# A change to a kernel

A Trainium2 kernel in raw Bass. Each change is traced through the code before it is run; then its result is given, and at the end why.

## The inputs

From the reference program:

~~~python
kernel_name = 'mk_decoder_postln_d4_seqx_r4_2b7e84'
~~~

The reference program's inputs, by name, type and shape:

~~~text
x: float32 [4, 512, 512]
ctx_512: float32 [4, 512, 128]
L0_attn_slope_rate: float32 [16, 1, 1]
L0_attn_W_qkvu: float32 [2048, 512]
L0_attn_W_out: float32 [512, 512]
L0_ffn_gate_w: float32 [512, 8]
L0_ffn_up_w: float32 [512, 2048]
L0_ffn_down_w: float32 [2048, 512]
L0_ffn_expert_weight: float32 [512, 512]
L0_ffn_ln_gamma: float32 [512]
L0_ffn_ln_beta: float32 [512]
L1_attn_qkv_w: float32 [16, 48]
L1_attn_conv_w0: float32 [8, 1, 3, 3]
L1_attn_conv_b0: float32 [8]
L1_attn_conv_w1: float32 [8, 1, 3, 3]
L1_attn_conv_b1: float32 [8]
L1_attn_proj_w: float32 [16, 16]
L1_attn_proj_b: float32 [16]
L1_attn_ln_w: float32 [16]
L1_attn_ln_b: float32 [16]
L1_xattn_Wq: float32 [128, 128]
L1_xattn_Wk: float32 [128, 128]
L1_xattn_gamma_raw: float32 []
L1_ffn_w_gate: float32 [2048, 512]
L1_ffn_w_up: float32 [2048, 512]
L1_ffn_w_down: float32 [512, 2048]
L2_attn_WQ_w: float32 [512, 512]
L2_attn_WQ_b: float32 [512]
L2_attn_WK_w: float32 [512, 512]
L2_attn_WK_b: float32 [512]
L2_attn_WV_w: float32 [512, 512]
L2_attn_WV_b: float32 [512]
L2_attn_WO_w: float32 [512, 512]
L2_attn_WO_b: float32 [512]
L2_xattn_Wq: float32 [512, 512]
L2_xattn_Wkv_expand: float32 [1024, 128]
L2_xattn_Wout: float32 [512, 512]
L2_ffn_gate_weight: float32 [64, 512]
L2_ffn_w_gate: float32 [64, 512, 192]
L2_ffn_w_up: float32 [64, 512, 192]
L2_ffn_w_down: float32 [64, 192, 512]
L3_attn_Wq: float32 [512, 512]
L3_attn_bq: float32 [512]
L3_attn_Wk: float32 [512, 512]
L3_attn_bk: float32 [512]
L3_attn_Wv: float32 [512, 512]
L3_attn_bv: float32 [512]
L3_attn_Wc: float32 [512, 512]
L3_attn_bc: float32 [512]
L3_xattn_W_k: float32 [128, 128]
L3_xattn_b_k: float32 [128]
L3_xattn_ln_gamma: float32 [512]
L3_xattn_ln_beta: float32 [512]
L3_ffn_w1: float32 [2048, 512]
L3_ffn_b1: float32 [2048]
L3_ffn_w2: float32 [512, 2048]
L3_ffn_b2: float32 [512]
~~~

## The kernel

This version passes the check below. Parts that the changes do not touch are left out, as marked.

~~~python
import numpy as np
import concourse.bass as bass
from concourse import mybir
F32 = mybir.dt.float32
BF16 = mybir.dt.bfloat16
F32R = mybir.dt.float32r
U32 = mybir.dt.uint32
I32 = mybir.dt.int32
ALU = mybir.AluOpType
ACT = mybir.ActivationFunctionType
AX = mybir.AxisListType
P = 128
NT = 16
# ... lines 14 to 19 left out
NX = 6
LAYERS = 11
class Engine:
    def __init__(self, nc, name, queue, counted):
        self.nc, self.name, self.queue, self.counted = nc, name, queue, counted
        self.sems, self.met, self.stage, self.n = {}, {}, None, 0
    def begin(self, stage):
        self.stage, self.n = stage, 0
        self.sems[stage] = self.nc.alloc_semaphore(f"{stage}_{self.name}_done")
    def done(self, *key):
        self.n += 1
        for kk in ((), key):
            self.counted[self.name, self.stage, kk] = self.n
        return self.sems[self.stage], 1
# ... lines 34 to 38 left out
    def wait_ge(self, other, *key, stage=None):
        if key and type(key[-1]) is int and key[-1] < 0:
            return
        at = other.value(key, stage or other.stage)
        if at is None:
            assert not key or self.counted.get("first"), (self.name, other.name, key, stage)
            return
        sem, n = at
        if self.met.get(sem.name, 0) < n:
            self.met[sem.name] = n
            self.queue.wait_ge(sem, n)
    def settle(self):
        if self.n:
            sem = self.sems[self.stage]
            if self.met.get(sem.name, 0) < self.n:
                self.met[sem.name] = self.n
                self.queue.wait_ge(sem, self.n)
class Transfers:
    def __init__(self, nc, n, counted):
        self.sems = [nc.alloc_semaphore(f"dma{i}_landed") for i in range(n)]
        self.name, self.counted, self.n, self.stage = "dma", counted, 0, None
# ... lines 60 to 62 left out
    def start(self, by, out, in_, *key, **kw):
        i, turn = self.n % len(self.sems), self.n // len(self.sems)
        self.n += 1
        if turn:
            if by.met.get(self.sems[i].name, 0) < 16 * turn:
                by.met[self.sems[i].name] = 16 * turn
                by.queue.wait_ge(self.sems[i], 16 * turn)
        by.queue.dma_start(out, in_, **kw).then_inc(self.sems[i], 16)
        self.counted["dma", self.stage, key] = i, 16 * turn + 16
class Banks:
    def __init__(self, k, aps):
        self.k, self.aps, self.n, self.by, self.at = k, aps, 0, [()] * len(aps), {}
    def take(self, *key, by):
        i = self.n % len(self.aps)
        self.n += 1
        for engine, *what in self.by[i]:
            self.k.pe.wait_ge(engine, *what)
        self.by[i], self.at[key] = by, i
        return self.aps[i]
    def of(self, *key):
        return self.aps[self.at[key]]
# ... lines 84 to 93 left out
class K:
    def __init__(self, nc, ins, out, counted):
        self.nc, self.ins, self.out = nc, ins, out
# ... lines 97 to 100 left out
        self.sp = Engine(nc, "sp", nc.sync, counted)
        self.dma = Transfers(nc, 24, counted)
        self.W = 51800
        self.arena_at = (nc.sbuf_base + 31) // 32 * 32
        self.arena = nc.alloc_sbuf_tensor("arena", [P, self.W], F32)
        self.ps = nc.alloc_psum_tensor("ps", [P, 8, 512], F32)
        self.off = 0
        self.nr = 0
        self.stages = []
    def alloc(self, shape, dt=F32):
        n = int(np.prod(shape))
        words = (n + 1) // 2 if dt == BF16 else n
        o = self.off = (self.off + 7) // 8 * 8
        self.off += words
        assert self.off <= self.W, f"sbuf {self.off}"
        return self.view(o, shape, dt)
    def shaped(self, a, shape):
        if len(shape) > 1:
            names = "abcde"[:len(shape)]
            kw = {names[i]: shape[i] for i in range(1, len(shape))}
            a = a.rearrange(f"p ({' '.join(names)}) -> p {' '.join(names)}", **kw)
        return a
    def view(self, o, shape, dt=F32):
        n = int(np.prod(shape))
        a = self.arena[:, o:o + (n if dt != BF16 else n // 2)]
        return self.shaped(a.bitcast(dt) if dt != F32 else a, shape)
    def rview(self, o, shape):
        n = int(np.prod(shape))
        self.nr = self.nr + 1
        a = self.nc.alloc_sbuf_tensor_at(f"r{self.nr}", [P, n], F32R, offset=self.arena_at + 4 * o)[:, :]
        return self.shaped(a, shape)
    def ralloc(self, shape):
        self.alloc(shape)
        return self.rview(self.off - int(np.prod(shape)), shape)
    def bank(self, i, n=1):
        return self.ps[:, i:i + n, :]
    def banks(self, first, n, width=1):
# ... lines 138 to 156 stand in the diff
        return self.nc.tensor.matmul(out, lhsT, rhs, start=start, stop=stop, skip_group_check=True)
    def tr(self, out, in_):
        ident = self.idb if in_.dtype == BF16 else self.idf
        n = in_.shape[0]
        return self.nc.tensor.transpose(out, in_, ident[0:n, 0:n])
    def start(self):
        nc, dma, sp, dve, pool = self.nc, self.dma, self.sp, self.dve, self.pool
        self.X = self.alloc([NT, D])
        self.idf = self.alloc([P])
        self.idb = self.alloc([P], BF16)
        self.mq = self.alloc([P], BF16)
        self.mk = self.alloc([P], BF16)
        self.nhalf = self.alloc([32])
        self.st = self.alloc([4, 8])
        self.mv = self.alloc([4, 4])
        self.zb = [self.alloc([D]) for _ in range(4)]
        self.thr = self.alloc([NT])
        self.bsc = self.alloc([8])
        self.mex, self.mrow = self.alloc([2, 3]), self.alloc([2])
        self.base = self.off
        for e in (self.pe, self.act, dve, pool):
            e.begin("start")
        dma.stage = "start"
        self.stages.append("start")
        tmp = self.view(self.base, [3, P])
        dma.start(sp, self.idf, self.ins["c_ident"], "ident")
        dma.start(sp, tmp, self.ins["c_masks"], "masks")
        self.load_x(0)
        dve.wait_ge(dma, "masks")
        nc.vector.tensor_copy(self.idb, tmp[:, 0, :]).then_inc(*dve.done("idb"))
        nc.vector.tensor_copy(self.mq, tmp[:, 1, :]).then_inc(*dve.done("mq"))
        nc.vector.tensor_copy(self.mk, tmp[:, 2, :]).then_inc(*dve.done("mk"))
        nc.gpsimd.memset(self.nhalf, -0.5).then_inc(*pool.done("nhalf"))
    def load_x(self, b):
        self.dma.start(self.sp, self.X[:, 4 * b:4 * b + 4, :], self.ins["x"][b].rearrange("(t p) d -> p t d", p=P), "x", b)
    def norm_stats(self, i):
        nc, dve, n = self.nc, self.dve, i % 4
        dve.wait_ge(dve, "z", i)
        nc.vector.bn_stats(self.st[:, n, 0:6], self.zb[n]).then_inc(*dve.done("bn", i))
        dve.wait_ge(dve, "bn", i)
        nc.vector.bn_aggr(self.mv[:, n, 0:2], self.st[:, n, 0:6]).then_inc(*dve.done("var", i))
    def norm_rstd(self, i):
        nc, dve, pool, n = self.nc, self.dve, self.pool, i % 4
        pool.wait_ge(dve, "var", i)
        nc.gpsimd.tensor_scalar(self.mv[:, n, 2:3], self.mv[:, n, 1:2], 1e-5, 1.0, ALU.add, ALU.mult).then_inc(
            *pool.done("vareps", i))
        pool.wait_ge(pool, "vareps", i)
        nc.gpsimd.tensor_tensor(self.mv[:, n, 3:4], self.mv[:, n, 2:3], self.nhalf[:, 0:1], ALU.pow).then_inc(
            *pool.done("rstd", i))
    def norm_x(self, i):
        nc, dve, pool, n = self.nc, self.dve, self.pool, i % 4
        dve.wait_ge(pool, "rstd", i)
        nc.vector.tensor_scalar(self.X[:, i % NT, :], self.zb[n], self.mv[:, n, 0:1], self.mv[:, n, 3:4],
                                ALU.subtract, ALU.mult).then_inc(*dve.done("x", i))
    def norm(self, i, last=NT - 1):
# ... lines 212 to 231 left out
    pe, act, dve, dma = k.pe, k.act, k.dve, k.dma
# ... lines 233 to 283 left out
    for _ in range(steps):
# ... lines 285 to 291 left out
    sp, dve, dma = k.sp, k.dve, k.dma
# ... lines 293 to 316 left out
def bits_dve(k, ring):
    nc, dve, dma = k.nc, k.dve, k.dma
    for n in range(3):
# ... lines 320 to 335 left out
        for c in range(16):
# ... lines 337 to 345 left out
            nc.vector.tensor_scalar(o, w, MAGIC, None, ALU.subtract).then_inc(*dve.done("bits", g))
            yield
def l0_attn(k):
    nc, ins, pe, act, dve, pool, sp, dma = k.nc, k.ins, k.pe, k.act, k.dve, k.pool, k.sp, k.dma
    k.stage("l0attn")
    k.off = k.base
# ... lines 352 to 355 left out
    R, S4, OB = k.banks(0, 3), k.banks(3, 4), k.banks(7, 1)
    XT, QT, KT = ([k.alloc([4, P]) for _ in range(2)] for _ in range(3))
# ... lines 358 to 570 left out
def split3(k, key, parts, x, res):
# ... lines 572 to 574 left out
    nc.vector.tensor_tensor(res, x, parts[0], ALU.subtract).then_inc(*dve.done(*key, "r1"))
# ... lines 576 to 578 left out
    nc.vector.tensor_tensor(res, res, parts[1], ALU.subtract).then_inc(*dve.done(*key, "r2"))
    dve.wait_ge(dve, *key, "r2")
    nc.vector.tensor_copy(parts[2], res).then_inc(*dve.done(*key))
def l0_xattn(k):
    nc, ins, pe, act, dve, pool, sp, dma = k.nc, k.ins, k.pe, k.act, k.dve, k.pool, k.sp, k.dma
    k.stage("l0xattn")
    k.off = k.base
# ... lines 586 to 604 left out
        for t4 in range(4):
# ... lines 606 to 650 left out
        for what, i, j in order():
# ... lines 652 to 703 left out
        for what, i, j in order():
# ... lines 705 to 733 left out
    def vector():
        former = -1, 0
        for what, i, j in order():
# ... lines 737 to 761 left out
            elif what == "back":
# ... lines 763 to 768 left out
                dst = oa[i % 2][:, 256 * j:256 * j + 256].rearrange("p (v g d) -> p v g d", g=4, d=16)
                nc.vector.tensor_tensor(dst, b4[:, :, :, 0:16], r.to_broadcast([P, 4, 4, 16]), ALU.mult).then_inc(*dve.done("oa", i, j))
            elif what == "over":
                dve.wait_ge(dve, "oa", i, 1)
                dve.wait_ge(dve, "x", i - 4)
                nc.vector.tensor_tensor(k.zb[i % 4], k.X[:, i, :], oa[i % 2], ALU.add).then_inc(*dve.done("z", i))
                k.norm(i)
    def gpsimd():
# ... lines 777 to 785 left out
        for what, i, j in order():
            if what == "prep":
# ... lines 788 to 793 left out
                for dst, src in ((2, 0), (3, 1), (5, 0)):
                    nc.gpsimd.tensor_copy(kv[:, :, dst, :], kv[:, :, src, :]).then_inc(*pool.done("kparts", i, j))
            elif what == "qsplit":
# ... lines 797 to 804 left out
                nc.gpsimd.tensor_tensor(res, sc, part[0], ALU.subtract).then_inc(*pool.done("qr1", i))
# ... lines 806 to 810 left out
                nc.gpsimd.tensor_tensor(res, res, part[2], ALU.subtract).then_inc(*pool.done("qr2", i))
# ... lines 812 to 814 left out
            elif what == "over":
                k.norm_rstd(i)
# ... lines 817 to 821 left out
def l0_ffn(k):
# ... lines 823 to 835 stand in the diff
        for t4 in range(4):
            yield "xt", t4
        for n in range(64 + 2):
# ... lines 839 to 848 stand in the diff
            yield "ticks", 4
# ... lines 850 to 855 stand in the diff
        yield "ticks", 400
    def loads():
# ... lines 858 to 861 left out
        dma.start(sp, WG, rows(ins["L0_ffn_gate_w"]), "wg")
# ... lines 863 to 868 stand in the diff
                k.turn(n, R, act)
# ... lines 870 to 877 left out
            elif what == "down":
                b, m = divmod(n, 16)
                pe.wait_ge(act, "hsq", n)
                pe.wait_ge(dma, "w2", m // 4)
                for t4 in range(4):
# ... lines 883 to 888 stand in the diff
                xt = XT[n // 4 % 2][:, :, n % 4 * P:n % 4 * P + P]
# ... lines 890 to 899 left out
    def scalar():
        for what, n in order():
# ... lines 902 to 907 left out
            elif what == "up":
                act.wait_ge(pe, "h", n)
                if n >= 4:
                    act.wait_ge(pe, "yd", n - 4, 3)
                nc.scalar.activation(HT[n % 4], H.of("h", n), ACT.Relu).then_inc(*act.done("h", n))
                act.wait_ge(act, "h", n)
                nc.scalar.activation(HT[n % 4], HT[n % 4], ACT.Square).then_inc(*act.done("hsq", n))
            elif what == "ticks":
                advance(k.thr_parts[1], n)
            elif what == "gate":
# ... lines 918 to 920 left out
                nc.scalar.activation(ES[n % 4], R.of("e", n), ACT.Copy, scale=sm[:, n, 8:9]).then_inc(*act.done("e", n))
    def vector():
        for what, n in order():
            if what == "finish":
                dve.wait_ge(pe, "yd", n // 4 * 16 + 15, n % 4)
                dve.wait_ge(act, "e", n)
                dve.wait_ge(dve, "z", n - 3)
                nc.vector.tensor_tensor(YS[n % 3], YB[n % 4], ES[n % 4], ALU.add).then_inc(*dve.done("y", n))
                dve.wait_ge(dve, "y", n)
# ... lines 930 to 942 stand in the diff
            elif what == "gate":
                dve.wait_ge(pe, "g", n)
                nc.vector.max(sm[:, n, 0:8], R.of("g", n)[:, 0:8]).then_inc(*dve.done("top8", n))
                dve.wait_ge(dve, "top8", n)
                nc.vector.tensor_tensor(sm[:, n, 8:9], sm[:, n, 0:1], sm[:, n, 1:2], ALU.add).then_inc(*dve.done("scale", n))
    def gpsimd():
        for what, n in order():
            if what == "finish":
                pool.wait_ge(dve, "yvar", n)
                nc.gpsimd.tensor_scalar(sm[:, n, 18:19], sm[:, n, 17:18], 1e-5, 1.0, ALU.add, ALU.mult).then_inc(
                    *pool.done("yvareps", n))
# ... lines 954 to 965 stand in the diff
    vector()
# ... lines 967 to 981 stand in the diff
    PR = [k.alloc([4096]) for _ in range(2)]
# ... lines 983 to 986 left out
    assert k.off <= k.W
    k.off = mark
    TN = k.alloc([16, 16, 32])
# ... lines 990 to 996 stand in the diff
    BD1 = BD[:, 1, 192:256].rearrange("p (x c) -> p x c", c=8)
    XV = XT.rearrange("p k (l r) -> p (k l) r", l=4)
# ... lines 999 to 1001 left out
    def order():
        yield "front", 0
        for n in range(NJ + 2):
# ... lines 1005 to 1010 left out
            if n < NJ:
                yield "soft", n
# ... lines 1013 to 1022 left out
    def wait_a2(engine, n):
        c = a2(n) - 2
# ... lines 1025 to 1035 stand in the diff
        for p8 in (0, 2, 1, 3, 4, 6, 5, 7):
            sset, lh, b2 = p8 // 4, p8 // 2 % 2, p8 % 2
            bb = 2 * sset + b2
            for c4 in range(4):
                src = TN[16 * p8:16 * p8 + 16].rearrange("p (t c) r x -> p c t (r x)", c=4)[:, c4]
# ... lines 1041 to 1055 stand in the diff
            if what == "front" and n < 8:
                for t2 in range(2):
                    for c2 in range(2):
                        r = R.take("q", n, t2, c2, by=((act, "l", n, t2, c2),))
                        for c in range(2):
                            l = XT[:, 2 * c2 + c, (2 * n + t2) * P:(2 * n + t2) * P + P]
                            k.mm(r[:, 256 * c:256 * c + 256], l, BD[:, 0, :], True, False)
                            t = k.mm(r[:, 256 * c + 192:256 * c + 256], ONE[0:1], BR[0:1, 0], False, True)
                        t.then_inc(*pe.done("q", n, t2, c2))
            elif what == "front":
                sset, c = (n - 8) // 4, (n - 8) % 4
                def col(il):
                    return XT[:, c, group(sset, il) * P:group(sset, il) * P + P]
                for i2 in range(4):
                    r = R.take("q", n, i2, by=((act, "qkv", n, i2),))
                    for j in range(2):
                        t = k.mm(r[:, 192 * j:192 * j + 192], col(2 * i2 + j), BD[:, 1, 0:192], True, True)
                    t.then_inc(*pe.done("q", n, i2))
                r = R.take("l", n, by=((act, "l", n),))
                for il in range(8):
                    o = r[:, 64 * il:64 * il + 64]
                    k.mm(o, ONE[0:1], BR[0:1, 1], True, False)
                    for j in range(3):
                        if 0 <= il + j - 1 < 8:
                            last = j == 2 or il == 7 and j == 1
# ... lines 1081 to 1100 left out
        for s, rl in skew(16, LAGS):
            if s == 0:
                r = RB.take("r", rl, by=((dve, "tn", rl),))
                c0 = 512 * (rl // 4) + rl % 4
                c1 = c0 + 509
                for h in range(2):
                    o = r[:, 0, 256 * h:256 * h + 256]
                    k.mm(o, YT1[:, h, c0:c1:4], BP[:, 0, :], True, False)
                    k.mm(o, YT2[:, h, c0:c1:4], BP[:, 1, :], False, False)
                    k.mm(o, ONE[0:1], LB[0:1, 0, 256 * h:256 * h + 256], False, True)
                for c in range(4):
# ... lines 1112 to 1120 stand in the diff
                act.wait_ge(pool, "av", n - 3)
                act.wait_ge(dve, "av", n - 3)
# ... lines 1123 to 1173 left out
        for s, rl in skew(16, LAGS):
            if s == 0:
                act.wait_ge(pe, "r", rl)
                act.wait_ge(dve, "yss", rl - 4)
                nc.scalar.activation(Z[rl % 4], RB.of("r", rl)[:, 0, :], ACT.Square).then_inc(*act.done("ysq", rl))
            elif s == 1:
# ... lines 1180 to 1192 stand in the diff
        wv = BD[:, 1, 0:192].rearrange("p (x c) -> p x c", c=24)[:, :, 16:24]
        for j in range(3):
            nc.vector.tensor_tensor(BV[:, j].rearrange("p (x c) -> p x c", c=8), wv,
                                    CW[:, 1, j].unsqueeze(1).to_broadcast([P, 8, 8]), ALU.mult).then_inc(*dve.done())
        wv = BD[:, 0, 0:192].rearrange("p (x c) -> p x c", c=24)[:, :, 16:24]
        l0 = BD[:, 0, 192:256].rearrange("p (x c) -> p x c", c=8)
        nc.vector.tensor_tensor(l0, wv, CW[:, 0, 1].unsqueeze(1).to_broadcast([P, 8, 8]), ALU.mult).then_inc(*dve.done())
        nc.vector.tensor_tensor(BD1[:, 0:7], wv[:, 0:7], CW[:, 0, 0].unsqueeze(1).to_broadcast([P, 7, 8]), ALU.mult).then_inc(*dve.done())
        dve.settle()
        nc.vector.tensor_tensor(l0[:, 1:8], l0[:, 1:8], BD1[:, 0:7], ALU.add).then_inc(*dve.done())
        dve.settle()
# ... lines 1204 to 1211 stand in the diff
            nc.vector.tensor_reduce(mean, w, AX.X, ALU.add).then_inc(*dve.done())
            dve.settle()
            nc.vector.tensor_scalar(mean, mean, 1.0 / 16, None, ALU.mult).then_inc(*dve.done())
            dve.settle()
# ... lines 1216 to 1224 stand in the diff
                dve.wait_ge(dve, "asum", n - 2)
                pv, q = PR[n % 2].rearrange("p (w i j c) -> p w i j c", w=8, i=8, j=8), Q[n % 3]
# ... lines 1227 to 1229 left out
            elif what == "soft":
# ... lines 1231 to 1240 left out
                nc.vector.tensor_tensor(sf, sf, m.unsqueeze(2).to_broadcast([P, 64, 8]), ALU.subtract).then_inc(*dve.done("centred", n))
# ... lines 1242 to 1247 left out
            elif what == "over":
# ... lines 1249 to 1257 left out
                nc.vector.tensor_reduce(AP, PR[n % 2].rearrange("p (s c) -> p s c", c=8), AX.X, ALU.add).then_inc(*dve.done("asum", n))
                dve.wait_ge(dve, "asum", n)
# ... lines 1260 to 1266 stand in the diff
            y, z, m = Y[rl % 4], Z[rl % 4], sm[rl % 4]
            y3, z3 = y.rearrange("p (x c) -> p x c", c=16), z.rearrange("p (x c) -> p x c", c=16)
            if s == 1:
                dve.wait_ge(act, "ysq", rl)
                dve.wait_ge(dve, "yn", rl - 4)
                nc.vector.tensor_reduce(m[:, 0, :], z3, AX.X, ALU.add).then_inc(*dve.done("yss", rl))
                dve.wait_ge(dve, "yss", rl)
                nc.vector.tensor_scalar(m[:, 0, :], m[:, 0, :], 1.0 / 16, 1e-5, ALU.mult, ALU.add).then_inc(*dve.done("yvar", rl))
            elif s == 2:
# ... lines 1276 to 1287 left out
                nc.vector.tensor_tensor(y3, RB.of("r", rl)[:, 0, :].rearrange("p (x c) -> p x c", c=16),
                                        m[:, 3, :].unsqueeze(2).to_broadcast([P, 32, 16]), ALU.mult).then_inc(*dve.done("yn", rl))
            elif s == 3:
                dve.wait_ge(pool, "yb", rl)
                nc.vector.tensor_tensor(TN[:, :, rl, :].rearrange("p c x -> p x c"), RB.of("r", rl)[:, 1, :].rearrange(
                    "p (x c) -> p x c", c=16), y3, ALU.add).then_inc(*dve.done("tn", rl))
        for i in range(NT):
            for lh in range(2):
                for c4 in range(4):
                    dve.wait_ge(dma, "out", i // 4, lh, c4)
            dve.wait_ge(dve, "x", i - 4)
# ... lines 1299 to 1304 stand in the diff
                pool.wait_ge(act, "l", n)
# ... lines 1306 to 1317 left out
            elif what == "lepe":
# ... lines 1319 to 1323 left out
                    nc.gpsimd.tensor_tensor(o, le, aa, ALU.add).then_inc(*pool.done("a2", n))
# ... lines 1325 to 1331 stand in the diff
                pool.wait_ge(dve, "yn", rl)
                nc.gpsimd.tensor_tensor(y, y, LB[:, 1, :], ALU.mult).then_inc(*pool.done("yg", rl))
                pool.wait_ge(pool, "yg", rl)
                nc.gpsimd.tensor_tensor(y, y, LB[:, 2, :], ALU.add).then_inc(*pool.done("yb", rl))
        for i in range(NT):
            k.norm_rstd(i)
# ... lines 1338 to 1342 left out
def bit_weights(k):
    k.WG, k.WU, k.WD = k.alloc([4, 2048], BF16), k.alloc([4, 2048], BF16), k.alloc([16, 512], BF16)
    k.HM = k.alloc([P])
    k.bitoff = k.off
def l1_xattn(k):
    nc, ins, pe, act, dve, pool, sp, dma = k.nc, k.ins, k.pe, k.act, k.dve, k.pool, k.sp, k.dma
    k.stage("l1xattn")
    k.off = k.base
    R = k.banks(0, 8)
    bit_weights(k)
    CT, W, gr = k.alloc([4, 512]), k.alloc([2, P]), k.alloc([4])
# ... lines 1354 to 1374 left out
    def tensor():
        for what, i in order():
            if what == "sims":
                pe.wait_ge(dma, "ct")
                pe.wait_ge(dma, "w")
                for j in range(2):
                    r = R.take("qk", i, j, by=((act, "qk", i, j),))
                    k.mm(r, W[:, j, :], CT[:, i, :], True, True).then_inc(*pe.done("qk", i, j))
# ... lines 1383 to 1396 left out
        for what, i in order():
# ... lines 1398 to 1423 left out
        for what, i in order():
# ... lines 1425 to 1444 left out
        for what, i in order():
# ... lines 1446 to 1456 left out
def l1_ffn(k):
    nc, ins, pe, act, dve, pool, sp, dma = k.nc, k.ins, k.pe, k.act, k.dve, k.pool, k.sp, k.dma
    k.stage("l1ffn")
    k.off = k.bitoff
    R = k.banks(0, 8)
    XQ = [k.alloc([512]) for _ in range(2)]
    XB = [k.alloc([512], BF16) for _ in range(2)]
    XT = [k.alloc([4, P], BF16) for _ in range(2)]
    IM = [k.alloc([2048]) for _ in range(2)]
    IT = k.alloc([16, P])
    HA, HB = ([k.alloc([2048]) for _ in range(2)] for _ in range(2))
    YB = [k.alloc([2048], BF16) for _ in range(2)]
    YT = [k.alloc([16, P], BF16) for _ in range(2)]
    SG = [k.alloc([512]) for _ in range(3)]
    sm = k.alloc([NT, 12])
# ... lines 1472 to 1474 left out
    early = k.W - 4104
# ... lines 1476 to 1487 left out
    def butterfly(f, i, lv, op):
        src, dst = (HA, HB) if lv % 2 == 0 else (HB, HA)
# ... lines 1490 to 1492 left out
    def tensor():
        for what, i in order("hadamard down up turn"):
# ... lines 1495 to 1521 left out
            elif what == "down":
                pe.wait_ge(act, "yb", i)
# ... lines 1524 to 1533 left out
    def scalar():
        for what, i in order("hadamard scale down up clip up2 turn quant"):
# ... lines 1536 to 1540 left out
            elif what in ("up", "up2"):
                for c in (0, 1) if what == "up" else (2, 3):
# ... lines 1543 to 1546 left out
                    nc.scalar.activation(SG[n % 3], R.of("g", i, c), ACT.Silu, scale=sm[:, i, 2:3]).then_inc(*act.done("g", i, c))
            elif what == "hadamard":
# ... lines 1549 to 1552 left out
                for c in range(4):
                    act.wait_ge(pe, "ha", i, c)
                    act.wait_ge(act, "yb", i - 2)
# ... lines 1556 to 1562 left out
            elif what == "clip":
                act.wait_ge(dve, "clip", i)
                act.wait_ge(pe, "yt", i - 2, 1) if i >= 2 else None
                nc.scalar.activation(YB[i % 2], HA[i % 2], ACT.Identity, bias=MG[:, 1:2]).then_inc(*act.done("yb", i))
# ... lines 1567 to 1577 left out
    def vector():
        for what, i in order("quant stats hadamard clip down up"):
# ... lines 1580 to 1601 left out
            elif what == "hadamard":
# ... lines 1603 to 1605 left out
                butterfly(nc.vector.tensor_tensor, i, 0, ALU.subtract).then_inc(*dve.done("b0", i))
                dve.wait_ge(dve, "b0", i)
                butterfly(nc.vector.tensor_tensor, i, 1, ALU.add).then_inc(*dve.done("b1", i))
                butterfly(nc.vector.tensor_tensor, i, 1, ALU.subtract).then_inc(*dve.done("b1", i))
# ... lines 1610 to 1633 left out
    def gpsimd():
# ... lines 1635 to 1637 left out
        for what, i in order("hadamard down"):
            if what == "hadamard":
                pool.wait_ge(dve, "b1", i)
                butterfly(nc.gpsimd.tensor_tensor, i, 2, ALU.add).then_inc(*pool.done("b2", i))
                butterfly(nc.gpsimd.tensor_tensor, i, 2, ALU.subtract).then_inc(*pool.done("b2", i))
                pool.wait_ge(pool, "b2", i)
                butterfly(nc.gpsimd.tensor_tensor, i, 3, ALU.add).then_inc(*pool.done("b3", i))
                butterfly(nc.gpsimd.tensor_tensor, i, 3, ALU.subtract).then_inc(*pool.done("b3", i))
# ... lines 1646 to 1669 left out
    sp, dve, dma = k.sp, k.dve, k.dma
# ... lines 1671 to 1691 left out
def ternary_dve(k, ring):
    nc, dve, dma = k.nc, k.dve, k.dma
    for n in range(2):
# ... lines 1695 to 1711 left out
        for c in range(16):
# ... lines 1713 to 1719 left out
            nc.vector.scalar_tensor_tensor(out=o, in0=w, scalar=hi, in1=o, op0=ALU.is_ge, op1=ALU.subtract).then_inc(
# ... lines 1721 to 1745 left out
    pe, act, dve, dma = k.pe, k.act, k.dve, k.dma
# ... lines 1747 to 1789 left out
def route_dve(k, what, i, ring):
    nc, pe, act, dve, pool, dma = k.nc, k.pe, k.act, k.dve, k.pool, k.dma
    j = i % 2
    ee, mm, rw, sc, t8, s8 = k.rEE[j], k.rMM[j], k.rRW[j], k.rSC[j], k.rT8[j], k.rS8[j]
# ... lines 1794 to 1798 left out
    elif what == "exp":
# ... lines 1800 to 1802 left out
        nc.vector.tensor_scalar(ee, ee, t8[:, 2:3], None, ALU.mult).then_inc(*dve.done("soft", i))
        dve.wait_ge(dve, "soft", i)
# ... lines 1805 to 1840 left out
    elif what == "table":
# ... lines 1842 to 1854 left out
        nc.vector.tensor_copy(PF[:, 2, :], ring.of("before")[:, 0:NE]).then_inc(*dve.done("before"))
# ... lines 1856 to 1871 left out
        nc.vector.tensor_tensor(EX[:, 1, :, 3], k.rIO[:, 0:2], EX[:, 0, :, 3], ALU.subtract).then_inc(*dve.done("less"))
# ... lines 1873 to 1884 left out
    dve, pool, dma = k.dve, k.pool, k.dma
# ... lines 1886 to 1891 left out
def l2_attn(k):
    nc, ins, pe, act, dve, pool, sp, dma = k.nc, k.ins, k.pe, k.act, k.dve, k.pool, k.sp, k.dma
    k.stage("l2attn")
    k.off = k.base
# ... lines 1896 to 1898 left out
    BQ, BK, BV, BO = k.alloc([4]), k.alloc([4]), k.alloc([512]), k.alloc([512])
    XB = [k.alloc([512]) for _ in range(2)]
    XT = k.alloc([4, 512])
# ... lines 1902 to 1906 left out
    mres, RZ, MX, ONE = k.alloc([16]), k.alloc([512]), k.alloc([2, 4, 4]), k.alloc([32])
# ... lines 1908 to 1910 left out
    CT = [WK[:, 1, :], WK[:, 2, :], WK[:, 3, :], WV[:, 1, :]]
    S, R, OB, ZB = k.banks(0, 2, 2), k.banks(4, 2), k.banks(6, 1), k.banks(7, 1)
# ... lines 1913 to 1928 left out
        for t4 in range(4):
            yield "xt", t4
        for what in ("q", "k"):
# ... lines 1932 to 1982 left out
        for what, n in order():
# ... lines 1984 to 2012 left out
    def tensor():
        part = ternary_pe(k, R)
        for what, n in order():
# ... lines 2016 to 2092 left out
            elif what == "pv":
                m, kt = divmod(u, 4)
                _, q0 = seen(kt)
                if kt == 0:
                    ob = OB.take("o", n // 4, by=((dve, "ot", n // 4),))
                    zb = ZB.take("z", n // 4, by=((dve, "rz", n // 4),))
                pe.wait_ge(pool, "pm", n)
# ... lines 2100 to 2124 left out
        for what, n in order():
# ... lines 2126 to 2155 left out
    def vector():
# ... lines 2157 to 2160 left out
        for what, n in order():
# ... lines 2162 to 2164 left out
            elif what == "v" and n < NT:
# ... lines 2166 to 2169 left out
                nc.vector.tensor_tensor(V[b % 2][:, t4, :], R.of("v", n), BV, ALU.add).then_inc(*dve.done("v", n))
# ... lines 2171 to 2213 left out
        for what, n in order():
# ... lines 2215 to 2232 left out
def l3_attn(k):
    nc, ins, pe, act, dve, pool, sp, dma = k.nc, k.ins, k.pe, k.act, k.dve, k.pool, k.sp, k.dma
    k.stage("l3attn")
    k.off = k.base
    SC = float(32) ** -0.5
    WQ, WK, WV, WO = k.early
    BQ, BK, BV, BO = k.alloc([4]), k.alloc([4]), k.alloc([512]), k.alloc([512])
    XT = [k.alloc([4, 512]) for _ in range(2)]
# ... lines 2241 to 2244 left out
    S, R = k.banks(0, 3, 2), k.banks(6, 2)
    heads = [slice(32 * g, 32 * g + 32) for g in range(4)]
    def order():
        for t4 in range(4):
# ... lines 2249 to 2270 left out
        for what, n in order():
# ... lines 2272 to 2317 left out
        for what, n in order():
# ... lines 2319 to 2346 left out
        for what, n in order():
# ... lines 2348 to 2385 left out
        for what, n in order():
# ... lines 2387 to 2395 left out
def l2_ffn(k):
    nc, ins, pe, act, dve, pool, sp, dma = k.nc, k.ins, k.pe, k.act, k.dve, k.pool, k.sp, k.dma
    k.stage("l2ffn")
    k.off = k.base
# ... lines 2400 to 2403 left out
    XG = [k.alloc([512]) for _ in range(NX)]
    XT = [k.alloc([4, P]) for _ in range(2)]
    SG, HH = [k.alloc([192]) for _ in range(2)], [k.alloc([3, P]) for _ in range(2)]
    HT = [k.alloc([3, P]) for _ in range(2)]
    YG = [k.alloc([512]) for _ in range(4)]
    end = k.off
    early = k.W - 8200
    assert k.off <= k.W and end <= early
    k.early = [k.view(early + 2048 * j, [4, 512]) for j in range(4)]
# ... lines 2413 to 2415 left out
    R = k.banks(0, 8)
# ... lines 2417 to 2425 left out
        of = {}
# ... lines 2427 to 2485 left out
        for what, n in blocks():
# ... lines 2487 to 2520 left out
        for what, n in blocks():
# ... lines 2522 to 2533 left out
        for what, n in blocks():
# ... lines 2535 to 2575 left out
        for what, n in blocks():
# ... lines 2577 to 2596 left out
def l3_xattn(k):
    nc, ins, pe, act, dve, pool, sp, dma = k.nc, k.ins, k.pe, k.act, k.dve, k.pool, k.sp, k.dma
    k.stage("l3xattn")
    k.off = k.base
# ... lines 2601 to 2605 left out
    XT = [k.alloc([4, P]) for _ in range(2)]
    OT = [k.alloc([P]) for _ in range(2)]
    ZZ = [k.alloc([512]) for _ in range(4)]
    sm = k.alloc([NT, 16])
    TB = [k.alloc([8192], BF16) for _ in range(2)]
    R = k.banks(0, 8)
# ... lines 2612 to 2712 left out
                nc.gpsimd.tensor_tensor(z, z, GB[:, 1, :], ALU.add).then_inc(*pool.done("zb", i))
# ... lines 2714 to 2720 left out
def l3_ffn(k):
    nc, ins, pe, act, dve, pool, sp, dma = k.nc, k.ins, k.pe, k.act, k.dve, k.pool, k.sp, k.dma
    k.stage("l3ffn")
    k.off = k.ternoff
    W1, W2 = k.tW1, k.tW2
# ... lines 2726 to 2729 left out
    YS = [k.alloc([512]) for _ in range(3)]
    YB, H, R = k.banks(0, 4).aps, k.banks(4, 2), k.banks(6, 2)
    def order():
        for t4 in range(4):
# ... lines 2734 to 2750 left out
        for what, n in order():
# ... lines 2752 to 2776 left out
        for what, n in order():
# ... lines 2778 to 2791 left out
        for what, n in order():
# ... lines 2793 to 2797 left out
                nc.vector.tensor_tensor(XL[n // 4 % 2][:, :, c], quad(R.of("xt", n)), XH[n // 4 % 2][:, :, c].bitcast(F32), ALU.subtract
                                        ).then_inc(*dve.done("xl", n))
# ... lines 2800 to 2811 left out
        for what, n in order():
# ... lines 2813 to 2843 left out
def layout_rest(a, d, T, rep, f):
# ... lines 2845 to 2875 left out
    pm = np.zeros((P, P), f)
# ... lines 2877 to 2881 left out
    bd = np.zeros((8, 16, 2, 8, 24), f)
    pw = np.asarray(a["L1_attn_proj_w"])
    bp = np.zeros((16, 8, 2, 16, 16), f)
# ... lines 2885 to 2893 left out
    cw = np.stack([np.stack([c0[:, 1, 0], c0[:, 1, 1], c0[:, 1, 2], np.asarray(a["L1_attn_conv_b0"])]),
                   np.stack([c1[:, 0, 1], c1[:, 1, 1], c1[:, 2, 1], np.asarray(a["L1_attn_conv_b1"])])])
    d["L1_cw"] = rep(cw, P, 2, 4, 8)
    lb = np.stack([np.tile(np.asarray(a["L1_attn_" + n]), 32) for n in ("proj_b", "ln_w", "ln_b")])
# ... lines 2898 to 2918 left out
    k.dma.stage = "out"
# ... lines 2920 to 2930 left out
        ins = {name[3:]: nc.dram_tensor(name, v.shape, mybir.dt.from_np(v.dtype), kind="ExternalInput").ap()
               for name, v in arrays.items()}
# ... lines 2933 to 2937 left out
~~~

## The check

Each version is built for the chip and then run in the instruction-level simulator with its race detector on. The run must end, and the outputs must be finite and agree with the reference within bounds. A version can fail by a data race, a semaphore race, a deadlock, NaN or inf, wrong values, a read of memory that it has not written, or a refusal by the build. The simulator fills memory that was never written with NaN and refuses most reads of bytes that still belong to an earlier tile.

## Change 1, to the kernel above

~~~diff
--- before.py
+++ after.py
@@ -138,19 +138,19 @@
         if width == 1:
             return Banks(self, [self.bank(first + j)[:, 0, :] for j in range(n)])
         return Banks(self, [self.bank(first + width * j, width) for j in range(n)])
-    def stage(self, label):
+    def stage(self, label, soft=False):
         engines = (self.pe, self.act, self.dve, self.pool)
         for e in engines + (self.sp,):
             for o in engines:
-                if self.stages:
+                if self.stages and not soft:
                     e.wait_ge(o)
             for i, sem in enumerate(self.dma.sems):
                 n = 16 * ((self.dma.n - i + len(self.dma.sems) - 1) // len(self.dma.sems))
-                if e.met.get(sem.name, 0) < n:
+                if not soft and e.met.get(sem.name, 0) < n:
                     e.met[sem.name] = n
                     e.queue.wait_ge(sem, n)
-        for e in engines + (self.sp,):
-            e.begin(label) if e is not self.sp else None
+        for e in engines:
+            e.begin(label)
         self.dma.stage = label
         self.stages.append(label)
     def mm(self, out, lhsT, rhs, start, stop):
@@ -823,13 +823,17 @@
     nc, ins, pe, act, dve, pool, sp, dma = k.nc, k.ins, k.pe, k.act, k.dve, k.pool, k.sp, k.dma
     k.stage("l0ffn")
     k.off = k.base
+    k.l1_consts = [k.alloc(shape) for shape in ([2, 256], [2, 256], [2, 4, 8], [3, 512], [P])]
+    k.l1_off = k.off
     W1, W2 = k.alloc([4, 2048]), k.alloc([16, 512])
     WE, WG, G = k.alloc([4, 512]), k.alloc([4, 8]), k.alloc([2, 512])
     XT = [k.alloc([4, 512]) for _ in range(2)]
     HT = [k.alloc([512]) for _ in range(4)]
     YS = [k.alloc([512]) for _ in range(3)]
     ES = [k.alloc([512]) for _ in range(4)]
+    XG = [k.alloc([512]) for _ in range(4)]
     sm = k.alloc([NT, 24])
+    assert k.off <= k.W - 5000
     YB, H, R = k.banks(0, 4).aps, k.banks(4, 2), k.banks(6, 2)
     k.ring = R
     def order():
@@ -839,10 +843,12 @@
             b, m = divmod(n, 16)
             if n < 64:
                 yield "up", n
-            if n >= 2:
+            if 2 <= n < 62:
                 yield "down", n - 2
             if m == 1 and b:
                 for t4 in range(4):
+                    if b == 4:
+                        yield "last", t4
                     yield "finish", 4 * b - 4 + t4
                     if b > 1 or t4:
                         yield "finish2", 4 * b - 5 + t4
@@ -850,6 +856,9 @@
             if m == 8 and b < 3:
                 for t4 in range(4):
                     yield "xt", 4 * b + 4 + t4
+            if m == 4 and n < 64:
+                for t4 in range(4):
+                    yield "xg", 4 * b + t4
             if 10 <= m <= 13:
                 yield "gate", 4 * b + m - 10
         yield "finish2", NT - 1
@@ -863,6 +872,8 @@
         dma.start(sp, G, ins["L0_ffn_ln"], "g")
         for j in range(4):
             dma.start(sp, W2[:, 4 * j:4 * j + 4, :], w2[:, 4 * j:4 * j + 4, :], "w2", j)
+        for a, n in zip(k.l1_consts, ("L1_bd", "L1_bp", "L1_cw", "L1_lb", "c_perm")):
+            dma.start(sp, a[:, :, 0:192] if n == "L1_bd" else a, ins[n], n)
     def tensor():
         for what, n in order():
             if what == "xt":
@@ -883,6 +894,11 @@
                     if m == 0:
                         pe.wait_ge(dve, "y", 4 * b - 4 + t4)
                     k.mm(YB[t4], HT[n % 4][:, t4 * P:t4 * P + P], W2[:, m, :], m == 0, m == 15).then_inc(*pe.done("yd", n, t4))
+            elif what == "last":
+                for m in range(12, 16):
+                    pe.wait_ge(act, "hsq", 48 + m)
+                    t = k.mm(YB[n], HT[m % 4][:, n * P:n * P + P], W2[:, m, :], False, m == 15)
+                t.then_inc(*pe.done("yd", 63, n))
             elif what == "ticks":
                 advance(k.thr_parts[0], n)
             elif what == "gate":
@@ -930,13 +946,16 @@
                 nc.vector.bn_stats(sm[:, n, 9:15], YS[n % 3]).then_inc(*dve.done("ybn", n))
                 dve.wait_ge(dve, "ybn", n)
                 nc.vector.bn_aggr(sm[:, n, 16:18], sm[:, n, 9:15]).then_inc(*dve.done("yvar", n))
+                dve.wait_ge(dve, "yvar", n)
+                dve.wait_ge(dma, "g")
+                nc.vector.scalar_tensor_tensor(out=YS[n % 3], in0=YS[n % 3], scalar=sm[:, n, 16:17], in1=G[:, 0, :], op0=ALU.subtract,
+                                               op1=ALU.mult).then_inc(*dve.done("yg", n))
             elif what == "finish2":
                 dve.wait_ge(pool, "yrstd", n)
-                nc.vector.tensor_scalar(YS[n % 3], YS[n % 3], sm[:, n, 16:17], sm[:, n, 19:20], ALU.subtract, ALU.mult).then_inc(
-                    *dve.done("yn", n))
-                dve.wait_ge(pool, "yb", n)
+                dve.wait_ge(pool, "xg", n)
                 dve.wait_ge(dve, "x", n - 4)
-                nc.vector.tensor_tensor(k.zb[n % 4], YS[n % 3], k.X[:, n, :], ALU.add).then_inc(*dve.done("z", n))
+                nc.vector.scalar_tensor_tensor(out=k.zb[n % 4], in0=YS[n % 3], scalar=sm[:, n, 19:20], in1=XG[n % 4], op0=ALU.mult,
+                                               op1=ALU.add).then_inc(*dve.done("z", n))
                 k.norm(n)
             elif what == "ticks":
                 advance(k.thr_parts[2], n)
@@ -954,12 +973,11 @@
                 pool.wait_ge(pool, "yvareps", n)
                 nc.gpsimd.tensor_tensor(sm[:, n, 19:20], sm[:, n, 18:19], k.nhalf[:, 0:1], ALU.pow).then_inc(*pool.done("yrstd", n))
             elif what == "finish2":
-                pool.wait_ge(dve, "yn", n)
+                k.norm_rstd(n)
+            elif what == "xg":
                 pool.wait_ge(dma, "g")
-                nc.gpsimd.tensor_tensor(YS[n % 3], YS[n % 3], G[:, 0, :], ALU.mult).then_inc(*pool.done("yg", n))
-                pool.wait_ge(pool, "yg", n)
-                nc.gpsimd.tensor_tensor(YS[n % 3], YS[n % 3], G[:, 1, :], ALU.add).then_inc(*pool.done("yb", n))
-                k.norm_rstd(n)
+                pool.wait_ge(dve, "z", n - 4)
+                nc.gpsimd.tensor_tensor(XG[n % 4], k.X[:, n, :], G[:, 1, :], ALU.add).then_inc(*pool.done("xg", n))
     loads()
     tensor()
     scalar()
@@ -967,15 +985,14 @@
     gpsimd()
 def l1_attn(k):
     nc, ins, pe, act, dve, pool, sp, dma = k.nc, k.ins, k.pe, k.act, k.dve, k.pool, k.sp, k.dma
-    k.stage("l1attn")
-    k.off = k.base
+    k.stage("l1attn", soft=True)
+    k.off = k.l1_off
     xt_off = k.off
     OWN = 4
     XT = k.alloc([4, 2048])
     YT1, YT2 = k.alloc([2, 2048]), k.alloc([2, 2048])
-    BD, BV, BR = k.alloc([2, 256]), k.alloc([3, 64]), k.alloc([2, 64])
-    ONE, BP, PM = k.alloc([P]), k.alloc([2, 256]), k.alloc([P])
-    CW, LB = k.alloc([2, 4, 8]), k.alloc([3, 512])
+    BD, BP, CW, LB, PM = k.l1_consts
+    BV, BR, ONE = k.alloc([3, 64]), k.alloc([2, 64]), k.alloc([P])
     mark = k.off
     Q = [k.alloc([8, 8, 16]) for _ in range(3)]
     VT = [k.alloc([8, 8, 8]) for _ in range(3)]
@@ -990,7 +1007,7 @@
     Y, Z = ([k.alloc([512]) for _ in range(4)] for _ in range(2))
     sm = [k.alloc([4, 32]) for _ in range(4)]
     OUT = k.view(xt_off, [NT, 512])
-    R, RB = k.banks(0, 3), k.banks(0, 4, 2)
+    early, R, RB = k.banks(4, 2), k.banks(0, 3), k.banks(0, 4, 2)
     AP = k.bank(3)[:, 0, :]
     SP = [k.bank(4 + j)[:, 0, :].rearrange("p (w i j) -> p w i j", w=8, i=8) for j in range(2)]
     QP = [k.bank(6 + j)[:, 0, 0:64 * OWN].rearrange("p (w i c) -> p w i c", w=OWN, i=8) for j in range(2)]
@@ -1025,11 +1042,6 @@
         if c >= 0:
             engine.wait_ge(pe, "bt", c if c < 8 else 2 * c - 7, 1)
     def loads():
-        dma.start(sp, BD[:, :, 0:192], ins["L1_bd"], "bd")
-        dma.start(sp, BP, ins["L1_bp"], "bp")
-        dma.start(sp, CW, ins["L1_cw"], "cw")
-        dma.start(sp, LB, ins["L1_lb"], "lb")
-        dma.start(sp, PM, ins["c_perm"], "pm")
         for rl in range(16):
             sp.wait_ge(dve, "tn", rl)
         sp.wait_ge(pe, "r", 15)
@@ -1041,15 +1053,15 @@
                 p0 = 32 * c4 + lh
                 dma.start(sp, OUT[p0:p0 + 31:2, 4 * bb:4 * bb + 4, :], src, "out", bb, lh, c4)
     def tensor():
-        pe.wait_ge(dma, "pm")
+        pe.wait_ge(dma, "c_perm", stage="l0ffn")
+        pe.wait_ge(act, stage="l0ffn")
         for i in range(NT):
-            r = R.take("xt", i, by=((act if i % 2 else dve, "xt", i),))
+            pe.wait_ge(dve, "x", i, stage="l0ffn")
+            r = early.take("xt", i, by=((act, "xt", i),))
             for c in range(4):
                 t = k.mm(r[:, c * P:c * P + P], k.X[:, i, c * P:c * P + P], PM, True, True)
             t.then_inc(*pe.done("xt", i))
         pe.wait_ge(act, "xt", NT - 1)
-        pe.wait_ge(dve, "xt", NT - 2)
-        pe.wait_ge(dma, "bd")
         pe.wait_ge(pool, "one")
         pe.wait_ge(dve, "consts")
         for what, n in order():
@@ -1112,9 +1124,14 @@
                     t = k.tr(r[:, 1, c * P:c * P + P], XT[:, c, c0:c1:4])
                 t.then_inc(*pe.done("r", rl))
     def scalar():
-        for i in range(1, NT, 2):
+        for i in range(NT):
             act.wait_ge(pe, "xt", i)
-            xcol(nc.scalar.activation, i, func=ACT.Copy).then_inc(*act.done("xt", i))
+            col = 256 * (i // 8) + 64 * (i // 4 % 2) + 16 * (i % 4)
+            dst = XV[:, :, col:col + 144].rearrange("p m (h n) -> p m h n", n=16)[:, :, 0:9:8]
+            nc.scalar.activation(dst, early.of("xt", i).rearrange("p (m h n) -> p m h n", h=2, n=16), ACT.Copy).then_inc(
+                *act.done("xt", i))
+        act.wait_ge(dve, stage="l0ffn")
+        act.wait_ge(pool, stage="l0ffn")
         for what, n in order():
             if what == "front":
                 q, le = Q[n % 3], LE[n % 3]
@@ -1180,13 +1197,11 @@
                 act.wait_ge(dve, "yvar", rl)
                 act.wait_ge(dve, "yn", rl - 4)
                 nc.scalar.activation(sm[rl % 4][:, 1, :], sm[rl % 4][:, 0, :], ACT.Sqrt).then_inc(*act.done("ystd", rl))
-    def xcol(copy, i, **kw):
-        col = 256 * (i // 8) + 64 * (i // 4 % 2) + 16 * (i % 4)
-        dst = XV[:, :, col:col + 144].rearrange("p m (h n) -> p m h n", n=16)[:, :, 0:9:8]
-        return copy(dst, R.of("xt", i).rearrange("p (m h n) -> p m h n", h=2, n=16), **kw)
     def vector():
-        for name in ("bd", "cw"):
-            dve.wait_ge(dma, name)
+        for name in ("L1_bd", "L1_cw", "L1_bp", "L1_lb"):
+            dve.wait_ge(dma, name, stage="l0ffn")
+        for e in (pe, pool, dve):
+            dve.wait_ge(e, stage="l0ffn")
         for br in range(2):
             nc.vector.tensor_copy(BR[:, br].rearrange("p (x c) -> p x c", c=8), CW[:, br, 3].unsqueeze(1).to_broadcast([P, 8, 8])
                                   ).then_inc(*dve.done())
@@ -1204,8 +1219,6 @@
         nc.vector.tensor_tensor(BD1[:, 0:7], wv[:, 1:8], CW[:, 0, 2].unsqueeze(1).to_broadcast([P, 7, 8]), ALU.mult).then_inc(*dve.done())
         dve.settle()
         nc.vector.tensor_tensor(l0[:, 0:7], l0[:, 0:7], BD1[:, 0:7], ALU.add).then_inc(*dve.done("consts"))
-        dve.wait_ge(dma, "bp")
-        dve.wait_ge(dma, "lb")
         for w, name in ((BP.rearrange("p b (x c) -> p (b x) c", c=16), "weights"), (LB[:, 0, :].rearrange("p (x c) -> p x c", c=16), "bias")):
             mean = mz[0].rearrange("p a b -> p (a b)")[:, 0:32]
             dve.settle()
@@ -1216,9 +1229,6 @@
             nc.vector.tensor_tensor(w, w, mean.unsqueeze(2).to_broadcast([P, 32, 16]), ALU.subtract).then_inc(
                 *dve.done("centred " + name))
         dve.also("centred weights")
-        for i in range(0, NT, 2):
-            dve.wait_ge(pe, "xt", i)
-            xcol(nc.vector.tensor_copy, i).then_inc(*dve.done("xt", i))
         for what, n in order():
             if what == "qk":
                 dve.wait_ge(act, "l", n)
@@ -1260,7 +1270,6 @@
                 dve.wait_ge(pool, "a2", n - 2)
                 nc.vector.tensor_tensor(AA[n % 2].rearrange("p w i c -> p (w i) c"), aa, r.unsqueeze(2).to_broadcast([P, 64, 8]), ALU.mult
                                         ).then_inc(*dve.done("attn", n))
-        dve.wait_ge(dma, "lb")
         for e in (act, dve, pool, pe):
             dve.wait_ge(e, *{"act": ("yt", NJ - 1, 1), "dve": ("attn", NJ - 1), "pool": ("a2", NJ - 1), "pe": ("bt", NJ - 1, 1)}[e.name])
         for s, rl in skew(16, LAGS):
@@ -1299,6 +1308,8 @@
             nc.vector.tensor_tensor(k.zb[i % 4], k.X[:, i, :], OUT[:, i, :], ALU.add).then_inc(*dve.done("z", i))
             k.norm(i)
     def gpsimd():
+        pool.wait_ge(pe, stage="l0ffn")
+        pool.wait_ge(dve, stage="l0ffn")
         nc.gpsimd.memset(ONE, 1.0).then_inc(*pool.done("one"))
         for what, n in order():
             if what == "qk":
@@ -1325,7 +1336,6 @@
                 else:
                     nc.gpsimd.tensor_tensor(o[:, :, 8 * (n % 2):8 * (n % 2) + 8, :], le.rearrange("p w i c -> p i w c"),
                                             aa.rearrange("p w i c -> p i w c"), ALU.add).then_inc(*pool.done("a2", n))
-        pool.wait_ge(dma, "lb")
         for s, rl in skew(16, LAGS):
             y = Y[rl % 4]
             if s == 2:
~~~

### Trace

1. Hunks in diff order.
- `stage`: gains `soft`, which drops the engine and DMA waits.
- `l0_ffn` allocation: L1 constants at `k.base`, four `XG` tiles, an assert.
- `order`: "down" stops at 59; "last" and "xg" are added.
- `loads`: five L1 constant transfers, issued by sp.
- `tensor`: "last" does m=12..15 per YB bank.
- `vector`: two fused `scalar_tensor_tensor` instructions replace the old chain.
- `gpsimd`: "xg" computes X+G[1]; the multiply and add on YS go.
- `l1_attn`: soft stage, `early` on banks 4 and 5, constants not reloaded.
- l1 engines: all xt copies on act, and new waits with `stage="l0ffn"`.

2. Space in l0ffn. The constants are 512+512+64+1536+128 = 2752 words. W1 and W2 are 16384, then WE 2048, WG 32, G 1024, XT 4096, HT 2048, YS 1536, ES 2048, XG 2048, sm 384: 34400 in all. The base is X 8192 + zb 2048 + small items, near 10680. The total is about 45080 against 51800-5000 = 46800, so the assert holds with about 6.9 KB per partition left. The threshold buffers' own placement is left out. The l1 total is the same set of tensors in another order.

3. Is any "down" lost or repeated? `2 <= n < 62` gives downs 0..59. At n=65 (b=4, m=1), `last` t4 uses m=12..15 with `hsq` 48+m = 60..63, HT slots 0..3 and W2[m]. Up 63 waits for yd (59,3), which PE issues at n=61, before up 63. HT 60..63 is never overwritten afterwards. "last" uses start=False, so it adds to the bank begun by down 48, and the next banks are separate. It posts `yd` (63,t4), exactly what finish 12..15 waits for (`n // 4 * 16 + 15` = 63). No printed wait names yd 60..62. W2's last part was waited for by downs 12..15 on the same queue.

4. Could `xg` deadlock pool? At n=4 xg 0..3 skip the z wait. At n=20 xg 7 needs z 3, which dve issues at n=33, after finish 4. Finish 4 needs yd (31,0), e 4 and z 1. Finish2 3 needs yrstd 3 (pool, n=17) and xg 3 (n=4), both earlier in pool's order. The rstd of tiles 0..2 also precedes xg 7. At n=52 xg 15 needs z 11, issued at n=65, needing yrstd 11 (n=49) and xg 11 (n=36). The PE instructions in between wait on act, dve and DMA in the printed lines. No cycle forms.

5. Is X read by xg before norm overwrites it? `pool.wait_ge` for xg n precedes z n on dve, and norm_x n follows z n through the stats and rstd. XG slot reuse waits for z n-4. Both directions close.

6. In finish2, does dve see its own `yg` write of YS? No wait names yg. The Trainium skill's Vector engine page says consecutive Vector instructions do not make a read after write safe, so a semaphore is needed. For n=0, finish 1 intervenes and waits for y 1, a higher count on the same in-order semaphore, so yg 0 is covered. For n=3, finish 4 waits for y 4. For n=15, nothing finishes after it, but finish2 14 runs norm_stats(14), which waits for z 14, counted after yg 15. All cases close. Reuse of YS[n%3] still waits for z n-3.

7. Arithmetic: (y-mean)*g, then *rstd + (x+beta), equals the old result apart from rounding. The operands are SBUF tensors with [P,1] scalars, legal for VectorE. G is waited for by both engines.

8. Are the constants safe to load during l0ffn? That stage remains hard, so sp has waited for l0xattn, and no l0ffn tile covers the 2752 words. BD columns 0:192 arrive by DMA, 192:256 are written by dve. Dve waits for bd, cw, bp and lb before its first increment in l1; PE's `consts` wait and pool's `yn` wait inherit these. PM is waited for directly by PE. The removed pool wait for lb is thereby covered.

9. Early xt phase. PE waits for all of act's l0ffn work and for x i, then writes banks 4 and 5. Those were H, read only by act, whose read of h 63 is done. YB (0..3) and R (6,7), perhaps still read by dve, are untouched. Act writes l1 XT, 8192 words at `k.l1_off`, exactly W1's range: 2752 is a multiple of 8, so the start is the same. W1 is read only by PE matmuls, which precede PE xt i; the skill's TensorE page states matmuls complete in program order.

10. Other overlays. BV, BR and ONE land on WE, read by PE; dve and pool each wait for PE's l0ffn end. Act waits for dve and pool before Q, and for PE's q results. Dve has no wait on act's l0ffn end: could it overwrite something act still uses? Act's e 15 was waited for by finish 15, and hsq 63 by PE's `last`, which dve waits for through PE. Only act's threshold work in ticks remains, and its buffers and the place of `mz` are left out; the printed lines show no overlap.

11. Main l1 phase. PE's first write to banks 0..2 follows dve `consts`, behind dve's wait for its own l0ffn end, so YB reads are finished. Banks 4 and 5 are released by act xt 15. Pool's `one` follows its waits for pe and dve. No l1 wait is needed by an l0ffn instruction, so no new cycle appears. The removed dve xt copies have no remaining printed waiter.

12. DMA semaphores: a reuse waits for 16*turn before starting, so the carried-over waits for the constants are met only by their own transfers. Semaphores of l0ffn keep separate names and are not cleared.

13. Weighing: no printed fault. The riskiest access is act's early write of XT over W1 while l0ffn's tail runs, closed by `act.wait_ge(pe, "xt", i)` and matmul order. The residual doubt is act's unseen threshold work against dve's early l1 writes. The forecast is a pass.

Verdict before the run: it passes the check (chance of passing: 84 in 100).

### Result

The version passed the check. It also gave the right result on a Trainium2 chip.

## Why change 1 passed

A near version failed with a data race:

~~~text
RaceCondition: Single-core race (core 0)
WRITE(arena) without proper synchronization with prior op READ(arena) which is DVE instruction #1777, but this WRITE is only synchronized with DVE instructions through #1773.
Prior Instruction I-14585 : DVE TensorReduce wait:S[l1attn_dve_done]>=13 out=[dt.float32@arena_set+45432:[[51800, 128], [1, 32]]] in=[dt.float32@arena_set+43416:[[51800, 128], [16, 32], [1, 16]]] op=AluOpType.add axis=AxisListType.X  update:S[l1attn_dve_done]++1
[cut]
~~~

From that version to this one:

~~~diff
--- before.py
+++ after.py
@@ -824,4 +824,6 @@
     k.stage("l0ffn")
     k.off = k.base
+    k.l1_consts = [k.alloc(shape) for shape in ([2, 256], [2, 256], [2, 4, 8], [3, 512], [P])]
+    k.l1_off = k.off
     W1, W2 = k.alloc([4, 2048]), k.alloc([16, 512])
     WE, WG, G = k.alloc([4, 512]), k.alloc([4, 8]), k.alloc([2, 512])
@@ -832,5 +834,4 @@
     XG = [k.alloc([512]) for _ in range(4)]
     sm = k.alloc([NT, 24])
-    k.l1_consts = [k.alloc(shape) for shape in ([2, 256], [2, 256], [2, 4, 8], [3, 512], [P])]
     assert k.off <= k.W - 5000
     YB, H, R = k.banks(0, 4).aps, k.banks(4, 2), k.banks(6, 2)
@@ -986,5 +987,5 @@
     nc, ins, pe, act, dve, pool, sp, dma = k.nc, k.ins, k.pe, k.act, k.dve, k.pool, k.sp, k.dma
     k.stage("l1attn", soft=True)
-    k.off = k.base
+    k.off = k.l1_off
     xt_off = k.off
     OWN = 4
~~~

The easiest place to break is the space of the preloaded constants. `soft=True` removes the barrier, and `BD, BP, CW, LB, PM` must outlive `l0_ffn` while `l1_attn` lays out its own tiles. They now sit first, from `k.base`, and `k.off = k.l1_off` starts every l1 tile behind them.

The near version put them after `sm` and restarted l1 at `k.base`. The printed sizes end `k.base` at 10674, which `alloc` rounds up to 10680 for the first tile, so the constants began at 42328 and `LB` at 43416. That is the address read by the `TensorReduce` in the message: the reduction for `"bias"`. Its wait for 13 matches the ten increments through `"consts"` plus three for `"weights"`, and makes #1777 the fourteenth. A writer synchronized only through #1773 therefore knew DVE up to `"consts"`, four instructions earlier. The writer is not named; likely it is an l1 working tile written on Scalar or Pool after PE's `pe.wait_ge(dve, "consts")`.

The rule, from the message: a write needs an ordering after every earlier read of the same words. No wait supplied it there. In the passing version disjoint space removes the need for it. A chip run of the near version: not run.

The trace in hindsight. The forecast was right. Steps 8 to 10 decided it, with the waits and overlays between the stages. No conclusion is false here, but step 5 names the wrong wait: z n is held behind xg n by `dve.wait_ge(pool, "xg", n)`, not by a `pool.wait_ge`. Step 8 tested the constants only against l0ffn tiles; it did not ask whether l1 tiles could cover them, which is how the near version failed. Step 9 noted that l1's XT begins after 2752 words, the fact that closes it, without drawing that conclusion. Step 6 rested on the left-out body of `norm` for tile 15, step 9 on left-out reads of W1, and step 10 left the threshold buffers and `mz` open. The pass settles these doubts for the checker; the chip run adds a right result, not a proof of order.

To carry over. When constants are loaded a stage early and the stage barrier goes, compare their addresses with the tiles of both stages, the one that loads them and the one that uses them, and count which increment each overwriting engine has really waited for.
